# Late-image tail of the combine step: four separate y slots in arena_a, output summed in place in x1_all, and half-image output stores

A Trainium2 kernel in raw Bass, reviewed for correctness before it was run.

## The reference

~~~python
import numpy as np
import jax
import jax.numpy as jnp
def _softmax(x, axis=-1):
    return jax.nn.softmax(x, axis=axis)
def _gelu(x):
    return jax.nn.gelu(x, approximate=True)
def _silu(x):
    return jax.nn.silu(x)
def _sigmoid(x):
    return jax.nn.sigmoid(x)
def _layernorm(x, axis=-1, eps=1e-05):
    m = jnp.mean(x, axis=axis, keepdims=True)
    v = jnp.var(x, axis=axis, keepdims=True)
    return (x - m) / jnp.sqrt(v + eps)
def _scatter_add(tgt, idx, src, axis=0):
    return tgt.at[idx].add(src)
def _segment_sum(src, seg, n):
    return jax.ops.segment_sum(src, seg, n)
kernel_name = 'mk_metaformer_d1_conv_nchw512_r4_e4b340'
def setup_inputs(seed: int=0):
    np.random.seed(seed)
    _w = jnp.asarray
    def _rec_inputs():
        import jax
        import jax.numpy as jnp
        _gk = jax.random.key(seed)
        x = 7.22e-05 + 1 * jax.random.normal(jax.random.fold_in(_gk, 1), (16, 128, 32, 32), jnp.float32)
        return x
    x = _rec_inputs()
    def _L0_conv_setup():
        import jax, jax.numpy as jnp
        import numpy as np
        NUM_HEADS = 8
        HEAD_SIZE = 16
        N_EMBED = 128
        key = jax.random.key(seed)
        ks = jax.random.split(key, 6)
        B, C, H, W = (16, N_EMBED, 32, 32)
        x = jax.random.normal(ks[0], (B, C, H, W), dtype=jnp.float32)
        s = 1.0 / np.sqrt(N_EMBED)
        Wq = jax.random.normal(ks[1], (NUM_HEADS, N_EMBED, HEAD_SIZE), dtype=jnp.float32) * s
        Wk = jax.random.normal(ks[2], (NUM_HEADS, N_EMBED, HEAD_SIZE), dtype=jnp.float32) * s
        Wv = jax.random.normal(ks[3], (NUM_HEADS, N_EMBED, HEAD_SIZE), dtype=jnp.float32) * s
        Wproj = jax.random.normal(ks[4], (NUM_HEADS * HEAD_SIZE, N_EMBED), dtype=jnp.float32) * s
        bproj = jax.random.normal(ks[5], (N_EMBED,), dtype=jnp.float32) * 0.01
        return {'x': x, 'Wq': Wq, 'Wk': Wk, 'Wv': Wv, 'Wproj': Wproj, 'bproj': bproj}
    _L0_conv_all = _L0_conv_setup()
    _L0_conv_in = {k: v for k, v in _L0_conv_all.items() if k in ('Wq', 'Wk', 'Wv', 'Wproj', 'bproj')}
    del _L0_conv_all
    def _L0_ffn_setup():
        import jax, jax.numpy as jnp
        import numpy as np
        MIN_EXPERT_CAPACITY = 4
        EPS = 1e-09
        CAPACITY_FACTOR = 2.0
        def cumsum_exclusive(t, axis):
            return jnp.cumsum(t, axis=axis) - t
        def safe_one_hot(idx, depth):
            return jax.nn.one_hot(idx, depth + 1)[..., :depth]
        def top2_gating(x, w_gating):
            b, n, d = x.shape
            e = w_gating.shape[-1]
            raw_gates = jax.nn.softmax(jnp.einsum('bnd,de->bne', x, w_gating), axis=-1)
            gate_1 = jnp.max(raw_gates, axis=-1)
            index_1 = jnp.argmax(raw_gates, axis=-1)
            mask_1 = jax.nn.one_hot(index_1, e, dtype=raw_gates.dtype)
            gates_without_top1 = raw_gates * (1.0 - mask_1)
            gate_2 = jnp.max(gates_without_top1, axis=-1)
            index_2 = jnp.argmax(gates_without_top1, axis=-1)
            mask_2 = jax.nn.one_hot(index_2, e, dtype=raw_gates.dtype)
            denom = gate_1 + gate_2 + EPS
            gate_1 = gate_1 / denom
            gate_2 = gate_2 / denom
            density_1 = jnp.mean(mask_1, axis=-2)
            density_1_proxy = jnp.mean(raw_gates, axis=-2)
            loss = jnp.mean(density_1_proxy * density_1) * float(e * e)
            capacity = max(min(n, int(n * 2 * CAPACITY_FACTOR / e)), MIN_EXPERT_CAPACITY)
            cap_f = float(capacity)
            pos1 = cumsum_exclusive(mask_1, axis=-2) * mask_1
            mask_1 = mask_1 * (pos1 < cap_f).astype(mask_1.dtype)
            mask_1_count = jnp.sum(mask_1, axis=-2, keepdims=True)
            mask_1_flat = jnp.sum(mask_1, axis=-1)
            pos1 = jnp.sum(pos1, axis=-1)
            gate_1 = gate_1 * mask_1_flat
            pos2 = (cumsum_exclusive(mask_2, axis=-2) + mask_1_count) * mask_2
            mask_2 = mask_2 * (pos2 < cap_f).astype(mask_2.dtype)
            mask_2_flat = jnp.sum(mask_2, axis=-1)
            pos2 = jnp.sum(pos2, axis=-1)
            gate_2 = gate_2 * mask_2_flat
            combine = gate_1[..., None, None] * mask_1_flat[..., None, None] * jax.nn.one_hot(index_1, e, dtype=x.dtype)[..., None] * safe_one_hot(pos1.astype(jnp.int32), capacity)[..., None, :] + gate_2[..., None, None] * mask_2_flat[..., None, None] * jax.nn.one_hot(index_2, e, dtype=x.dtype)[..., None] * safe_one_hot(pos2.astype(jnp.int32), capacity)[..., None, :]
            dispatch = (combine > 0).astype(combine.dtype)
            return (dispatch, combine, loss)
        key = jax.random.key(seed)
        k_x, k_g, k_w1, k_w2 = jax.random.split(key, 4)
        b, n, d, e, h = (2, 1024, 128, 16, 512)
        x = jax.random.normal(k_x, (b, n, d), dtype=jnp.float32)
        w_gating = jax.random.normal(k_g, (d, e), dtype=jnp.float32) / np.sqrt(d)
        w1 = jax.random.normal(k_w1, (e, d, h), dtype=jnp.float32) / np.sqrt(d)
        w2 = jax.random.normal(k_w2, (e, h, d), dtype=jnp.float32) / np.sqrt(h)
        return {'x': x, 'w_gating': w_gating, 'w1': w1, 'w2': w2}
    _L0_ffn_all = _L0_ffn_setup()
    _L0_ffn_in = {k: v for k, v in _L0_ffn_all.items() if k in ('w_gating', 'w1', 'w2')}
    del _L0_ffn_all
    return {'x': x, 'L0_conv_Wq': _L0_conv_in['Wq'], 'L0_conv_Wk': _L0_conv_in['Wk'], 'L0_conv_Wv': _L0_conv_in['Wv'], 'L0_conv_Wproj': _L0_conv_in['Wproj'], 'L0_conv_bproj': _L0_conv_in['bproj'], 'L0_ffn_w_gating': _L0_ffn_in['w_gating'], 'L0_ffn_w1': _L0_ffn_in['w1'], 'L0_ffn_w2': _L0_ffn_in['w2']}
def reference(x, L0_conv_Wq, L0_conv_Wk, L0_conv_Wv, L0_conv_Wproj, L0_conv_bproj, L0_ffn_w_gating, L0_ffn_w1, L0_ffn_w2):
    import jax
    import jax.numpy as jnp
    def _L0_conv_ref(x, Wq, Wk, Wv, Wproj, bproj):
        import jax, jax.numpy as jnp
        import numpy as np
        NUM_HEADS = 8
        HEAD_SIZE = 16
        N_EMBED = 128
        B, C, H, W = x.shape
        T = H * W
        xs = jnp.reshape(x, (B, T, C))
        q = jnp.einsum('btc,hcd->bhtd', xs, Wq)
        k = jnp.einsum('btc,hcd->bhtd', xs, Wk)
        v = jnp.einsum('btc,hcd->bhtd', xs, Wv)
        scale = 1.0 / jnp.sqrt(jnp.asarray(HEAD_SIZE, dtype=x.dtype))
        scores = jnp.einsum('bhtd,bhsd->bhts', q, k) * scale
        att = jax.nn.softmax(scores, axis=-1)
        out = jnp.einsum('bhts,bhsd->bhtd', att, v)
        out = jnp.transpose(out, (0, 2, 1, 3)).reshape(B, T, -1)
        out = out @ Wproj + bproj
        return jnp.reshape(out, (B, C, H, W))
    def _L0_ffn_ref(x, w_gating, w1, w2):
        import jax, jax.numpy as jnp
        import numpy as np
        MIN_EXPERT_CAPACITY = 4
        EPS = 1e-09
        CAPACITY_FACTOR = 2.0
        def cumsum_exclusive(t, axis):
            return jnp.cumsum(t, axis=axis) - t
        def safe_one_hot(idx, depth):
            return jax.nn.one_hot(idx, depth + 1)[..., :depth]
        def top2_gating(x, w_gating):
            b, n, d = x.shape
            e = w_gating.shape[-1]
            raw_gates = jax.nn.softmax(jnp.einsum('bnd,de->bne', x, w_gating), axis=-1)
            gate_1 = jnp.max(raw_gates, axis=-1)
            index_1 = jnp.argmax(raw_gates, axis=-1)
            mask_1 = jax.nn.one_hot(index_1, e, dtype=raw_gates.dtype)
            gates_without_top1 = raw_gates * (1.0 - mask_1)
            gate_2 = jnp.max(gates_without_top1, axis=-1)
            index_2 = jnp.argmax(gates_without_top1, axis=-1)
            mask_2 = jax.nn.one_hot(index_2, e, dtype=raw_gates.dtype)
            denom = gate_1 + gate_2 + EPS
            gate_1 = gate_1 / denom
            gate_2 = gate_2 / denom
            density_1 = jnp.mean(mask_1, axis=-2)
            density_1_proxy = jnp.mean(raw_gates, axis=-2)
            loss = jnp.mean(density_1_proxy * density_1) * float(e * e)
            capacity = max(min(n, int(n * 2 * CAPACITY_FACTOR / e)), MIN_EXPERT_CAPACITY)
            cap_f = float(capacity)
            pos1 = cumsum_exclusive(mask_1, axis=-2) * mask_1
            mask_1 = mask_1 * (pos1 < cap_f).astype(mask_1.dtype)
            mask_1_count = jnp.sum(mask_1, axis=-2, keepdims=True)
            mask_1_flat = jnp.sum(mask_1, axis=-1)
            pos1 = jnp.sum(pos1, axis=-1)
            gate_1 = gate_1 * mask_1_flat
            pos2 = (cumsum_exclusive(mask_2, axis=-2) + mask_1_count) * mask_2
            mask_2 = mask_2 * (pos2 < cap_f).astype(mask_2.dtype)
            mask_2_flat = jnp.sum(mask_2, axis=-1)
            pos2 = jnp.sum(pos2, axis=-1)
            gate_2 = gate_2 * mask_2_flat
            combine = gate_1[..., None, None] * mask_1_flat[..., None, None] * jax.nn.one_hot(index_1, e, dtype=x.dtype)[..., None] * safe_one_hot(pos1.astype(jnp.int32), capacity)[..., None, :] + gate_2[..., None, None] * mask_2_flat[..., None, None] * jax.nn.one_hot(index_2, e, dtype=x.dtype)[..., None] * safe_one_hot(pos2.astype(jnp.int32), capacity)[..., None, :]
            dispatch = (combine > 0).astype(combine.dtype)
            return (dispatch, combine, loss)
        dispatch, combine, loss = top2_gating(x, w_gating)
        expert_inputs = jnp.einsum('bnd,bnec->ebcd', x, dispatch)
        hidden = jax.nn.relu(jnp.einsum('ebcd,edh->ebch', expert_inputs, w1))
        expert_outputs = jnp.einsum('ebch,ehd->ebcd', hidden, w2)
        output = jnp.einsum('ebcd,bnec->bnd', expert_outputs, combine)
        return output
    def _gn(v, G=32, eps=1e-05):
        B_, C_, H_, W_ = v.shape
        g = v.reshape(B_, G, C_ // G, H_, W_)
        m = jnp.mean(g, axis=(2, 3, 4), keepdims=True)
        s = jnp.var(g, axis=(2, 3, 4), keepdims=True)
        return ((g - m) / jnp.sqrt(s + eps)).reshape(v.shape)
    def _ln_c(v, eps=1e-06):
        m = jnp.mean(v, axis=1, keepdims=True)
        s = jnp.var(v, axis=1, keepdims=True)
        return (v - m) / jnp.sqrt(s + eps)
    def _ln_t(v, eps=1e-05):
        m = jnp.mean(v, axis=-1, keepdims=True)
        s = jnp.var(v, axis=-1, keepdims=True)
        return (v - m) / jnp.sqrt(s + eps)
    def _to_tokens(v):
        B_, C_, H_, W_ = v.shape
        return v.reshape(B_, C_, H_ * W_).transpose(0, 2, 1)
    def _from_tokens(t, like):
        B_, C_, H_, W_ = like.shape
        return t.transpose(0, 2, 1).reshape(B_, C_, H_, W_)
    x = x + _L0_conv_ref(_ln_c(x), L0_conv_Wq, L0_conv_Wk, L0_conv_Wv, L0_conv_Wproj, L0_conv_bproj)
    t = _to_tokens(x)
    t = t + _L0_ffn_ref(_ln_t(t), L0_ffn_w_gating, L0_ffn_w1, L0_ffn_w2)
    x = _from_tokens(t, x)
    return x
_drawn_inputs = setup_inputs
def setup_inputs(seed=0):
    import zlib
    import numpy as np
    out = dict(_drawn_inputs(seed))
    spreads = {}
    factors = {'L0_conv_bproj': 5.471}
    for name, (base, spread) in spreads.items():
        noise = np.random.default_rng([zlib.crc32(name.encode()), seed]).standard_normal(out[name].shape)
        drawn = base * np.exp(spread * noise) if base else spread * noise
        out[name] = jnp.asarray(drawn.astype(out[name].dtype))
    for name, factor in factors.items():
        out[name] = (out[name] * factor).astype(out[name].dtype)
    return out
~~~

## The kernel before

This version passed the check below.

Parts that the change does not touch are left out, as marked.

~~~python
from contextlib import ExitStack
import concourse.bass as bass
from concourse import mybir
FP32 = mybir.dt.float32
F32R = mybir.dt.float32r
BF16 = mybir.dt.bfloat16
I32 = mybir.dt.int32
ALU = mybir.AluOpType
ACT = mybir.ActivationFunctionType
AX = mybir.AxisListType
P = 128
B, C, T = 16, 128, 1024
H, D = 8, 16
HG = 4
G = H // HG
TB = T // P
HALF = T // 2
SCALE = 1.0 / float(D) ** 0.5
LN1_EPS, LN2_EPS = 1e-6, 1e-5
STAGES = G * 2
UNITS = TB * HG
SLOTS = STAGES * UNITS
LEAD = 45
MSLOT = 24
RING = 3
PRING = 16
NORMS = 14
BUSY = (3, 4, 5, 6, 7, 18, 19, 20, 21)
WEIGH_AT = [None] * UNITS
for _n in range(-1, UNITS // 4 - 1):
    WEIGH_AT[4 * _n + 6 if _n else 7] = _n
Q_PART = (0, 0, 1)
K_PART = (0, 1, 0)
STACK = 16 * len(Q_PART)
STACK_MOVES = 2 * len(Q_PART) * 2
MPARTS = 2
SIDES = 2
LAYERS = HG // SIDES
SIDE = P // SIDES
MROWS = MPARTS * HG
MAX_ROWS = SIDE - MPARTS
E = 16
HID = 512
HC = HID // P
CAP = T * 2 * 2 // E
GATE_EPS = 1e-9
REG = B * T + P
ROWW = C + 4
SKIP = 1 << 20
BLOCKS = 2 * B * T // P + E
XR = 8
WR = 4
WLEAD = 3
TAB_STEPS = 25
EARLY = 12
EARLY_BLOCKS = EARLY * 2 * T // P + E
EARLY_ROUND = EARLY_BLOCKS // XR + 1
ROUNDS = BLOCKS // XR
ROUTE_A, ROUTE_B = 23, 30
def wait(eng, sem, value):
    if isinstance(value, int) and value <= 0:
        return
    eng.wait_ge(sem, value)
def wait_apart(eng, passed, sem, value):
    wait(eng, sem, value)
    if not isinstance(value, int):
        eng.sem_inc(passed, 1)
def ring_free(n):
    return n - RING + 1 if n % SLOTS >= SLOTS % RING else n - SLOTS % RING + 1
def norms_before(b, s):
    return NORMS * b + (-4, 0, 3, 6, 10)[s + 1]
def metaformer(nc, x, wq, wk, wv, wproj, bproj, wgate, w1, w2, out):
    ctx = ExitStack()
    with ctx:
        def sb(name, shape, dt=FP32):
            return ctx.enter_context(nc.sbuf_tensor("sb_" + name, shape, dt))
        def sem(name):
            return ctx.enter_context(nc.semaphore(name))
        x_v = x.rearrange("b c h w -> b c (h w)")
        out_v = out.rearrange("b c h w -> b c (h w)")
        sorted_rows = nc.dram_tensor("sorted_rows", (E * REG + P, ROWW), FP32, kind="Internal").ap()
        expert_out = nc.dram_tensor("expert_out", (2 * B * T, C), FP32, kind="Internal").ap()
        w2_dram = nc.dram_tensor("w2_dram", (E, HID, C), FP32, kind="Internal").ap()
        table_dram = nc.dram_tensor("table_dram", (2, 3 * P), I32, kind="Internal").ap()
        arena_a = sb("arena_a", [P, PRING * HALF])
        probs = arena_a[:, :].rearrange("p (u t) -> p u t", u=PRING)
        w1_all = arena_a[:, :].rearrange("p (e h) -> p e h", e=E)
        late_y = arena_a[:, 0:4 * T].rearrange("p (s k j d) -> p s k j d", s=2, k=2, j=TB)
        late_o = arena_a[:, 4 * T:6 * T].rearrange("p (s t) -> p s t", s=2)
        arena_b = sb("arena_b", [P, 2 * G * LAYERS * T], F32R)
        stacks = arena_b[:, :].rearrange("p (o g l t) -> p o g l t", o=2, g=G, l=LAYERS)
        stacks_f = arena_b[:, :].bitcast(FP32).rearrange("p (o g l t) -> p o g l t", o=2, g=G, l=LAYERS)
        qs, ks = stacks[:, 0], stacks[:, 1]
        w2_all = arena_b[:, :].bitcast(FP32).rearrange("p (e c d) -> p e c d", e=E, c=HC)
        arena_c = sb("arena_c", [P, 4 * T + 2 * T])
        parts = arena_c[:, 0:4 * T].rearrange("p (o l t) -> p o l t", o=2, l=2)
        parts_r = arena_c[:, 0:4 * T].bitcast(F32R).rearrange("p (o l t) -> p o l t", o=2, l=2)
        att = arena_c[:, 4 * T:5 * T]
        o_n = arena_c[:, 5 * T:6 * T].rearrange("p (s n d) -> p s n d", s=2, n=HALF // 32)
        at = 0
        def cut(n):
            nonlocal at
            at += n
            return arena_c[:, at - n:at]
        w1_blk = cut(WR * HID).rearrange("p (s h) -> p s h", s=WR)
        w2_blk = cut(WR * HID).rearrange("p (s h) -> p s h", s=WR)
        hid = cut(2 * HID).rearrange("p (s h) -> p s h", s=2)
        x1_all = sb("x1_all", [P, B, T])
        x_in = sb("x_in", [P, T])
        xt = sb("xt", [P, TB, P])
        res = sb("res", [P, T])
        x1 = res
        tok = sb("tok", [P, TB, P])
        rows = sb("rows", [P, 2, TB, ROWW])
        rows_i = rows[:, :, :, :].rearrange("p k j w -> p (k j w)").bitcast(I32).rearrange(
            "p (k j w) -> p k j w", k=2, j=TB)
        v_st = sb("v_st", [P, TB, H, D])
        v_rows = v_st[:, :, :, :].rearrange("p j h d -> p j (h d)")
        flat_rows = rows[:, :, :, :].rearrange("p k j w -> p (k j w)")
        arena_d = sb("arena_d", [P, TB * H * 32])
        v_pad = arena_d[:, :].rearrange("p (j h d) -> p j h d", j=TB, h=H)
        blk_in = arena_d[:, 0:XR * ROWW].rearrange("p (s w) -> p s w", s=XR)
        blk_y = arena_d[:, XR * ROWW:XR * ROWW + WR * P].rearrange("p (s d) -> p s d", s=WR)
        blk_xt = arena_d[:, XR * ROWW + WR * P:XR * ROWW + (WR + 2) * P].rearrange("p (s d) -> p s d", s=2)
        blk_dest = arena_d[:, XR * ROWW + (WR + 2) * P:XR * ROWW + (WR + 2) * P + WR].bitcast(I32)
        o_t = sb("o_t", [P, HALF // 32, 32])
        o_rec = sb("o_rec", [P, HALF // 32])
        m_red = sb("m_red", [P, 2, UNITS])
        m_neg = sb("m_neg", [P, 2, HG * HG])
        m_parts_f = sb("m_parts", [P, HG, SIDES, MPARTS, LAYERS])
        m_parts = m_parts_f[:, :, :, :, :].rearrange("p t s a l -> p (t s a l)").bitcast(F32R).rearrange(
            "p (t s a l) -> p t s a l", t=HG, s=SIDES, a=MPARTS)
        m_row = sb("m_row", [P, HALF])
        stats = sb("stats", [P, 2, TB, 6])
        mean_var = sb("mean_var", [P, 2, TB, 2])
# ... lines 136 to 146 left out
        totals = counts[:, TB * 3 * E:].rearrange("p (m e) -> p m e", m=3)
        small = sb("small", [P, 12, TB])
        kept_n = sb("kept_n", [P, E])
        base2 = sb("base2", [P, E])
        base = sb("base", [P, E])
        early_base = sb("early_base", [P, E])
        dest_f = sb("dest_f", [P, TB, 2])
        place = sb("place", [P, 2, TB], I32)
        pad_row = sb("pad_row", [P, ROWW])
        pad_place = sb("pad_place", [P, E], I32)
        blk_f = sb("blk_f", [P, 8 * E + 12 * E + 9])
        blk_n = sb("blk_n", [P, 2 * E], I32)
        blk_i = sb("blk_i", [P, 2, 3], I32)
        table = x_in[0:1, 0:6 * P].bitcast(I32).rearrange("o (n b) -> o n b", n=2)
        ident = sb("ident", [P, P])
        ident_b = sb("ident_b", [P, P], BF16)
        ones_b = sb("ones_b", [P, P], BF16)
        tri_b = sb("tri_b", [P, P], BF16)
        mean_m = tok[:, 0, :]
        neg_half = sb("neg_half", [P, TB])
        e_rev = sb("e_rev", [P, TB, E])
        reg_base = sb("reg_base", [P, E])
        part_no = sb("part_no", [P, 1])
        blk_no = sb("blk_no", [P, 3])
        ones_e = sb("ones_e", [P, E])
        iota_i = tok[:, 1:3, :].rearrange("p j c -> p (j c)").bitcast(I32)
        wq_in = o_t[:, 0:8, :].rearrange("p n d -> p (n d)").rearrange("p (o h d) -> p o h d", o=2, h=H)
        wq_r = sb("wq_r", [P, 2, P])
        wv_sb = sb("wv_sb", [P, H, D])
        wp_sb = sb("wp_sb", [P, C])
        bias = sb("bias", [P, C])
        wg_sb = sb("wg_sb", [P, E])
        wg_c = sb("wg_c", [P, E])
        banks = ctx.enter_context(nc.psum_tensor("banks", [P, 8, HALF], FP32))
        ps_score, ps_max = banks[:, 0:RING], banks[:, RING:2 * RING]
        ps_pv, misc = banks[:, 6], banks[:, 7]
        ps_h, ps_xt = banks[:, 0:2], banks[:, 6:8]
        ps_o = [banks[:, 2 + s % 2, s // 2 * P:(s // 2 + 1) * P] for s in range(WR)]
        def y_of(b, k):
            if b >= EARLY:
                return late_y[:, b % 2, k]
            if b % 2 == 0:
                return (tok, xt)[k][:, :, :]
            return v_rows if k == 0 else flat_rows[:, 0:T].rearrange("p (j d) -> p j d", j=TB)
        def o_of(b):
            if b >= EARLY:
                return late_o[:, b % 2, :]
            return res[:, :] if b % 2 == 0 else flat_rows[:, T:2 * T]
        def ps_y(b, half):
            return banks[:, 2 * (b % 2) + half, :] if b >= EARLY else banks[:, 4 + half, :]
        setup = sem("setup")
        key_rows = sem("key_rows")
        w2_copied_out = sem("w2_copied_out")
        setup_v = sem("setup_v")
        weights_in = sem("weights_in")
        wg_mean = sem("wg_mean")
        x_loaded = sem("x_loaded")
        res_loaded = sem("res_loaded")
        xt_psum = sem("xt_psum")
        xt_copied = sem("xt_copied")
        ln1_stats = sem("ln1_stats")
        ln1_scale = sem("ln1_scale")
        xt_normed = sem("xt_normed")
        qk_psum = sem("qk_psum")
        qk_copied = sem("qk_copied")
        qk_parts = sem("qk_parts")
        stacked = [[sem(f"stacked{g}_{l}") for l in range(LAYERS)] for g in range(G)]
        v_psum = sem("v_psum")
        v_copied = sem("v_copied")
        v_placed = sem("v_placed")
        max_ready = sem("max_ready")
        max_taken = sem("max_taken")
        m_ready = sem("m_ready")
        m_split = sem("m_split")
        m_psum = sem("m_psum")
        m_copied = sem("m_copied")
        m_loaded = sem("m_loaded")
        scores_ready = sem("scores_ready")
        exp_done = sem("exp_done")
        pv_done = sem("pv_done")
        norm_steps = sem("norm_steps")
        pj_psum = sem("pj_psum")
        res_ready = sem("res_ready")
        x1_ready = sem("x1_ready")
        x1_stored = sem("x1_stored")
        tt_psum = sem("tt_psum")
        tok_copied = sem("tok_copied")
# ... lines 234 to 272 left out
        y_summed = sem("y_summed")
        yt_psum = sem("yt_psum")
        out_ready = sem("out_ready")
        out_stored = [sem(f"out_stored{s}") for s in range(2)]
        gp_passed = sem("gp_passed")
        sp_passed = sem("sp_passed")
        dve_passed = sem("dve_passed")
        SETUP = 19
        SETUP_IDENT = 2
        KEY_ROWS = 2 * SIDES
        WEIGHTS = (2 + 1 + H + 1 + 1) * 16
        STACKED = STACK_MOVES * 16
        block = ctx.enter_context(nc.Block())
        @block.sync
        def _(sp):
            def load_x(b):
                wait_apart(sp, sp_passed, xt_psum, 2 * b)
                sp.dma_start(x_in[:, :], x_v[b] if isinstance(b, int) else x_v[bass.ds(b, 1)].rearrange(
                    "a c t -> (a c) t")).then_inc(x_loaded, 16)
            def load_res(b):
                wait_apart(sp, sp_passed, x1_stored, 16 * b)
                wait_apart(sp, sp_passed, lg_psum, b)
                wait_apart(sp, sp_passed, tt_psum, 2 * b)
                sp.dma_start(res[:, :], x_v[b] if isinstance(b, int) else x_v[bass.ds(b, 1)].rearrange(
                    "a c t -> (a c) t")).then_inc(res_loaded, 16)
            def stack(b, g, l, moves, unit):
# ... lines 299 to 306 left out
            def load_m(b, s):
                g, half = s % STAGES // 2, s % 2
                wait_apart(sp, sp_passed, m_copied, STAGES * b + s + 1)
                for side in range(SIDES):
                    to = SIDE * side + MAX_ROWS
                    sp.dma_start(stacks_f[to:to + MPARTS, 0, g, :, half * HALF:(half + 1) * HALF],
                                 m_row[MPARTS * LAYERS * side:MPARTS * LAYERS * (side + 1), :]).then_inc(m_loaded, 16)
            def store_x1(b):
                wait_apart(sp, sp_passed, x1_ready, 2 * (b + 1))
                dst = x1_all[:, b, :] if isinstance(b, int) else x1_all[:, bass.ds(b, 1), :].rearrange(
                    "p a t -> p (a t)")
                sp.dma_start(dst, x1[:, :]).then_inc(x1_stored, 16)
# ... lines 319 to 350 left out
                load_m(b, 3)
                if not last:
                    stack(b + 1, 0, 1, every[9:], at + 90)
                    load_m(b, 4)
            for b in range(B):
                batch(b, b == 0, b == B - 1)
            sp.wait_ge(pv_done, 32 * B)
            sp.wait_ge(scattered, 256 * (B - 1))
            sp.dma_start(w1_all, w1.rearrange("e d h -> d e h")).then_inc(w1_loaded, 16)
            sp.wait_ge(w2_copied_out, 16)
            sp.dma_start(w2_all, w2_dram.rearrange("e (c p) d -> p e c d", p=P)).then_inc(w2_loaded, 16)
            store_x1(B - 1)
            sp.wait_ge(setup, SETUP)
            sp.dma_start(sorted_rows[E * REG:E * REG + P, :], pad_row[:, :]).then_inc(pads_written, 16)
            pad_regs = [sp.alloc_register(f"pad{e}") for e in range(E // 2)]
            def pad_half(half):
                sp.reg_load(pad_regs, pad_place[0:1, half * E // 2:(half + 1) * E // 2])
                for reg in pad_regs:
                    row = sp.snap(reg, min_val=0, max_val=E * REG)
                    sp.dma_start(sorted_rows[bass.ds(row, P), :], pad_row[:, :]).then_inc(pads_written, 16)
            sp.wait_ge(pads_ready, 1)
            pad_half(0)
            sp.wait_ge(tab_steps, TAB_STEPS)
            for n in range(2):
                sp.dma_start(table_dram[n].rearrange("(p c) -> p c", p=P), blk_i[:, n, :]).then_inc(tab_out, 16)
            pad_half(1)
            sp.wait_ge(tab_out, 32)
            sp.dma_start(table[:, :, :], table_dram.rearrange("(o n) b -> o n b", o=1)).then_inc(tab_in, 16)
            sp.wait_ge(tab_in, 16)
            sp.wait_ge(scattered, 256 * B)
            sp.wait_ge(pads_written, 16 * (E + 1))
            sp.wait_ge(pj_psum, 2 * B)
            def load_block(r, s):
                i = XR * r + s
                row = sp.value_load(table[0:1, 1, i:i + 1] if isinstance(i, int) else table[0:1, 1, bass.ds(i, 1)],
                                    min_val=0, max_val=E * REG)
                wait_apart(sp, sp_passed, y_scaled, i - XR + 1)
                wait_apart(sp, sp_passed, dest_copied, i - XR + 1)
                sp.dma_start(blk_in[:, s, :], sorted_rows[bass.ds(row, P), :]).then_inc(blk_loaded[s], 16)
            def load_y(b):
                wait(sp, yt_psum, 2 * (b - 1) if b < EARLY else 2 * (b - 1) if b > EARLY + 1 else 0)
                for k in range(2):
                    sp.dma_start(y_of(b, k), expert_out[k * B * T + b * T:k * B * T + (b + 1) * T, :].rearrange(
                        "(j p) d -> p j d", p=P)).then_inc(y_loaded[b % 2], 16)
            def store_out(b):
                wait(sp, out_ready, 2 * (b + 1))
                sp.dma_start(out_v[b], o_of(b)).then_inc(out_stored[b % 2], 16)
            for s in range(XR):
                load_block(0, s)
            with sp.Fori(1, EARLY_ROUND) as r:
                for s in range(XR):
                    load_block(r, s)
            for r in range(EARLY_ROUND, ROUNDS):
                b = 2 * (r - EARLY_ROUND)
                for s in range(XR):
                    load_block(r, s)
                    if s == 4 and b < EARLY:
                        for t in range(WR):
                            sp.wait_ge(y_stored[t], 16 * EARLY_BLOCKS // WR)
                        load_y(b)
                    if s == 5 and 0 < b <= EARLY:
                        store_out(b - 2)
                    if s == 7 and b < EARLY:
                        load_y(b + 1)
                    if s == 1 and b >= 4:
                        store_out(b - 3)
            store_out(EARLY - 1)
            for s in range(WR):
                sp.wait_ge(y_stored[s], 16 * (BLOCKS // WR))
            for b in range(EARLY, B):
                load_y(b)
                if b > EARLY:
                    store_out(b - 1)
            store_out(B - 1)
            for s in range(2):
                sp.wait_ge(out_stored[s], 16 * (B // 2))
        @block.gpsimd
        def _(gp):
            n = 0
            def step(inst):
                nonlocal n
                n += 1
                inst.then_inc(setup, 1)
            def eye(view, pattern, cm, base_, op, fill):
                gp.wait_ge(setup, n)
                step(nc.gpsimd.affine_select(out=view, in_=view, compare_op=op, fill=fill, base=base_,
                                             pattern=pattern, channel_multiplier=cm))
            step(nc.gpsimd.memset(ident[:, :], 0.0))
            eye(ident[:, :], [[-1, P]], 1, 0, ALU.not_equal, 1.0)
            step(nc.gpsimd.memset(ident_b[:, :], 0.0))
            eye(ident_b[:, :], [[-1, P]], 1, 0, ALU.not_equal, 1.0)
            step(nc.gpsimd.memset(ones_b[:, :], 1.0))
            step(nc.gpsimd.memset(tri_b[:, :], 1.0))
            eye(tri_b[:, :], [[1, P]], -1, 0, ALU.is_gt, 0.0)
            step(nc.gpsimd.memset(mean_m[:, :], 1.0 / C))
            step(nc.gpsimd.memset(v_pad[:, :, :, :], 1.0))
            step(nc.gpsimd.memset(rows[:, :, :, C + 2:ROWW], 0.0))
            step(nc.gpsimd.memset(neg_half[:, :], -0.5))
            step(nc.gpsimd.memset(ones_e[:, :], 1.0))
            step(nc.gpsimd.memset(pad_row[:, :], 0.0))
            gp.wait_ge(setup, n)
            step(nc.gpsimd.memset(pad_row[:, C:C + 1].bitcast(I32), SKIP))
            at_i = 0
            gp.wait_ge(setup, n)
            for pattern, start, cm, num in (
                ([[0, TB], [-1, E]], E, 0, TB * E), ([[REG, E]], 0, 0, E),
                ([[P, TB], [B * T, 2]], 0, 1, TB * 2), ([[0, 1]], 0, 1, 1), ([[1, 3]], 0, 3, 3),
            ):
                step(nc.gpsimd.iota(iota_i[:, at_i:at_i + num], pattern=pattern, base=start, channel_multiplier=cm))
                at_i += num
            assert n == SETUP, n
            gp.wait_ge(setup, n)
            nc.gpsimd.memset(stacks_f[SIDE + 32:2 * SIDE, 0, :, :, :], 0.0).then_inc(key_rows, 1)
            nc.gpsimd.memset(stacks_f[SIDE + 32:2 * SIDE, 1, :, :, :], 1.0).then_inc(key_rows, 1)
            gp.wait_ge(key_rows, KEY_ROWS)
            def ln_factors(b, which, eps, stats_done, done):
# ... lines 467 to 480 left out
            def split_qk(b, i):
                o, half = i // 2, i % 2
                cols = slice(half * HALF, (half + 1) * HALF)
                wait_apart(gp, gp_passed, qk_copied, 4 * b + i + 1)
                nc.gpsimd.tensor_scalar(parts_r[:, o, 0, cols], parts[:, o, 1, cols], 1.0, 0.0, ALU.mult,
                                        ALU.add).then_inc(qk_parts, 1)
                wait_apart(gp, gp_passed, qk_parts, 8 * b + 2 * i + 1)
                nc.gpsimd.tensor_tensor(out=parts_r[:, o, 1, cols], in0=parts[:, o, 1, cols],
                                        in1=parts[:, o, 0, cols], op=ALU.subtract).then_inc(qk_parts, 1)
            def place_v(b, g):
                wait_apart(gp, gp_passed, v_copied, 2 * (b + 1))
# ... lines 492 to 505 left out
            def fold(out, tile, op, step, after):
                n, src = E // 2, tile
                while n:
                    dst = folds[:, :, 0:n] if n > 1 else out.unsqueeze(2)
                    step(nc.gpsimd.tensor_tensor(out=dst, in0=src[:, :, 0:n], in1=src[:, :, n:2 * n], op=op))
                    src = folds
# ... lines 512 to 514 left out
            def place_rows(b):
# ... lines 516 to 521 left out
                def over(t):
                    return t.unsqueeze(1).to_broadcast([P, TB, E])
                m1, m2, m2s = (masks[:, :, i, :] for i in range(3))
                wait_apart(gp, gp_passed, cs_taken, b + 1)
# ... lines 526 to 567 left out
            def keep_counts():
                wait(gp, route_b, ROUTE_B * EARLY)
                nc.gpsimd.tensor_copy(early_base[:, :], base[:, :]).then_inc(early_counted, 1)
            def place_first(b):
# ... lines 572 to 616 left out
            def batch(b, first, last):
                at = SLOTS * b
                rest = range(8, 16) if b > 1 else range(0)
                for n in rest[:1]:
                    scatter(b - 2, n, at + 1)
# ... lines 622 to 635 left out
                if not first:
                    place_rows(b - 1)
                    if b == EARLY:
                        keep_counts()
                    for n in range(16 if last else 8):
                        scatter(b - 1, n, at + 96 + (2 if last else 4) * n)
            for b in range(B):
                batch(b, b == 0, b == B - 1)
# ... lines 644 to 658 left out
        def _(act):
# ... lines 660 to 670 left out
            def copy_qk(b, i):
                o, half = i // 2, i % 2
                wait(act, qk_psum, 4 * b + i + 1)
                if i == 0:
                    for g in range(G):
                        for l in range(LAYERS):
                            wait(act, stacked[g][l], STACKED * b)
                nc.scalar.activation(parts[:, o, 1, half * HALF:(half + 1) * HALF], misc[:, :],
                                     ACT.Copy).then_inc(qk_copied, 1)
            def copy_v(b, half):
# ... lines 681 to 697 left out
            def copy_rows(b, half):
                wait(act, rows_normed, TB * (b + 1))
                wait(act, scattered, 256 * b)
                js = slice(4 * half, 4 * half + 4)
                nc.scalar.activation(rows[:, 1, js, 0:C], rows[:, 0, js, 0:C], ACT.Copy).then_inc(rows_copied, 1)
            def copy_counts(b):
# ... lines 704 to 790 left out
        def _(dve):
# ... lines 792 to 816 left out
            def divide(b, s, step):
# ... lines 818 to 825 left out
                if step == 2:
                    nc.vector.tensor_tensor(out=o_n[:, half, :, D * g:D * (g + 1)], in0=o_t[:, :, 0:D],
                                            in1=o_rec[:, :].unsqueeze(2).to_broadcast([P, HALF // 32, D]),
                                            op=ALU.mult).then_inc(norm_steps, 1)
                if step == 3 and g == G - 1:
                    wait(dve, pj_psum, 2 * b if s >= 0 else 2 * (b - 1))
                    nc.vector.transpose(att[:, half * HALF:(half + 1) * HALF],
                                        o_n[:, half, :, :].rearrange("p n d -> p (n d)")).then_inc(norm_steps, 1)
            def norm_stats(b, which, copied, done, j):
                src = xt if which == 0 else tok
                wait(dve, copied, 2 * b + j // 4 + 1)
                nc.vector.bn_stats(stats[:, which, j, :], src[:, j, :]).then_inc(done, 1)
# ... lines 838 to 841 left out
            def add_residual(b, half):
                cols = slice(half * HALF, (half + 1) * HALF)
                wait(dve, pj_psum, 2 * b + half + 1)
                wait(dve, res_ready, b + 1)
                nc.vector.tensor_tensor(out=x1[:, cols], in0=misc[:, :], in1=res[:, cols],
                                        op=ALU.add).then_inc(x1_ready, 1)
            def wide(t, n=E):
                return t.unsqueeze(2).to_broadcast([P, TB, n])
            def choose(b):
                count = [0]
# ... lines 852 to 959 left out
            for i in range(4):
                o, half = i // 2, i % 2
                cols = slice(half * HALF, (half + 1) * HALF)
                dve.wait_ge(qk_copied, i + 1)
                nc.vector.tensor_copy(parts_r[:, o, 0, cols], parts[:, o, 1, cols]).then_inc(qk_parts, 1)
                dve.wait_ge(qk_parts, 2 * i + 1)
                nc.vector.tensor_tensor(out=parts_r[:, o, 1, cols], in0=parts[:, o, 1, cols], in1=parts[:, o, 0, cols],
                                        op=ALU.subtract).then_inc(qk_parts, 1)
            for m in range(LEAD):
# ... lines 969 to 1059 left out
            def three(t):
                return t.unsqueeze(1).to_broadcast([P, 3, 2 * E])
            dve.wait_ge(early_counted, 1)
            tab(nc.vector.tensor_tensor(out=counted[:, 0, :], in0=early_base[:, :], in1=reg_base[:, :], op=ALU.subtract))
# ... lines 1064 to 1076 left out
            tab(nc.vector.tensor_tensor(out=begin, in0=both_n, in1=begin, op=ALU.subtract))
            tab(nc.vector.tensor_tensor(out=le, in0=three(ends),
                                        in1=blk_no[:, :].unsqueeze(2).to_broadcast([P, 3, 2 * E]), op=ALU.is_le))
            tab(nc.vector.tensor_reduce(out=e_of, in_=le, axis=AX.X, op=ALU.add))
            tab(nc.vector.tensor_tensor(out=lb, in0=le, in1=three(begin), op=ALU.mult))
            tab(nc.vector.tensor_reduce(out=before_of, in_=lb, axis=AX.X, op=ALU.add))
            tab(nc.vector.tensor_tensor(out=row_of, in0=blk_no[:, :], in1=before_of, op=ALU.subtract))
            tab(nc.vector.tensor_scalar(row_of, row_of, float(P), None, ALU.mult))
            tab(nc.vector.tensor_scalar(before_of, e_of, float(E), -float(E), ALU.is_ge, ALU.mult))
            tab(nc.vector.tensor_tensor(out=e_of, in0=e_of, in1=before_of, op=ALU.add))
            tab(nc.vector.tensor_scalar(before_of, e_of, float(REG), None, ALU.mult))
            tab(nc.vector.tensor_tensor(out=row_of, in0=row_of, in1=before_of, op=ALU.add))
            tab(nc.vector.tensor_scalar(row_of, row_of, 0.0, None, ALU.max))
            tab(nc.vector.tensor_scalar(blk_i[:, 1, :], row_of, float(E * REG), None, ALU.min))
            tab(nc.vector.tensor_scalar(blk_i[:, 0, :], e_of, float(E - 1), None, ALU.min))
            assert tabs == TAB_STEPS, tabs
            dve.wait_ge(tab_in, 16)
            dve.wait_ge(w1_loaded, 16)
            dve.wait_ge(w2_loaded, 16)
            dve.wait_ge(pj_psum, 2 * B)
            e_regs = [dve.alloc_register(f"expert{s}") for s in range(XR)]
            def experts_of(i):
                dve.reg_load(e_regs, table[0:1, 0, i:i + XR] if isinstance(i, int) else table[0:1, 0, bass.ds(i, XR)])
                return [dve.snap(reg, min_val=0, max_val=E - 1) for reg in e_regs]
            def copy_weights(i, s, e):
                wait(dve, hid_psum, i - WR + 1)
                nc.vector.tensor_copy(w1_blk[:, s % WR, :], w1_all[:, bass.ds(e, 1), :].rearrange(
                    "p a h -> p (a h)")).then_inc(w1_copied, 1)
                wait(dve, y_psum, i - WR + 1)
                nc.vector.tensor_copy(w2_blk[:, s % WR, :], w2_all[:, bass.ds(e, 1), :, :].rearrange(
                    "p a c d -> p (a c d)")).then_inc(w2_copied, 1)
            def copy_dest(r, s):
                wait(dve, y_stored[s % WR], 16 * (XR // WR * r + s // WR))
                wait(dve, blk_loaded[s], 16 * (r + 1))
                nc.vector.tensor_copy(blk_dest[:, s % WR:s % WR + 1], blk_in[:, s, C:C + 1].bitcast(I32)).then_inc(dest_copied, 1)
            def sum_y(b):
                wait(dve, y_loaded[b % 2], 32 * (b // 2 + 1))
                nc.vector.tensor_tensor(out=y_of(b, 0), in0=y_of(b, 0), in1=y_of(b, 1),
                                        op=ALU.add).then_inc(y_summed, 1)
            def add_x1(b, half):
                wait(dve, out_stored[b % 2], 16 * (b // 2))
                wait(dve, yt_psum, 2 * b + half + 1)
                cols = slice(half * HALF, (half + 1) * HALF)
                nc.vector.tensor_tensor(out=o_of(b)[:, cols], in0=ps_y(b, half), in1=x1_all[:, b, cols],
                                        op=ALU.add).then_inc(out_ready, 1)
            def blocks(r, count, images=None):
                experts = experts_of(XR * r + WLEAD)
                for s in range(XR):
                    if s < count:
                        copy_weights(XR * r + s + WLEAD, s + WLEAD, experts[s])
                    copy_dest(r, s)
                    if images is not None:
                        if s == 0:
                            sum_y(images)
                        if s == 3:
                            add_x1(images, 0)
                            sum_y(images + 1)
                        if s == 4:
                            add_x1(images, 1)
                        if s == 6:
                            add_x1(images + 1, 0)
                        if s == 7:
                            add_x1(images + 1, 1)
            experts = experts_of(0)
            for s in range(WLEAD):
                copy_weights(s, s, experts[s])
            blocks(0, XR)
            with dve.Fori(1, EARLY_ROUND) as r:
                blocks(r, XR)
            dve.wait_ge(x1_stored, 16 * B)
            for r in range(EARLY_ROUND, ROUNDS):
                b = 2 * (r - EARLY_ROUND)
                blocks(r, XR if r < ROUNDS - 1 else XR - WLEAD, b if b < EARLY else None)
            sum_y(EARLY)
            for b in range(EARLY, B):
                if b + 1 < B:
                    sum_y(b + 1)
                for half in range(2):
                    add_x1(b, half)
        @block.tensor
        def _(pe):
# ... lines 1158 to 1181 left out
            def max_unit(b, m):
# ... lines 1183 to 1185 left out
                side, kh, t, l = u % SIDES, u // SIDES % 2, u // (2 * SIDES) % 4, u // (8 * SIDES)
                rows_of = slice(SIDE * side, SIDE * side + MAX_ROWS)
                if u % (8 * SIDES) == 0 and half == 0:
                    wait(pe, stacked[g][l], STACKED * (bb + 1))
                wait(pe, max_taken, SLOTS * b + ring_free(m))
                nc.tensor.matmul(ps_max[:, m % SLOTS % RING, :],
                                 qs[rows_of, g, l, half * HALF + t * P:half * HALF + (t + 1) * P],
                                 ks[rows_of, g, l, kh * HALF:(kh + 1) * HALF], start=True,
                                 stop=True).then_inc(max_ready, 1)
            def rows_of_maxima(b, s):
# ... lines 1196 to 1202 left out
            def score_unit(b, u):
# ... lines 1204 to 1206 left out
                l, side = h // SIDES, h % SIDES
                rows_of = slice(SIDE * side, SIDE * (side + 1))
                if u % UNITS == 0:
                    wait(pe, m_loaded, 16 * SIDES * (STAGES * b + s + 1))
                wait(pe, exp_done, SLOTS * b + ring_free(u))
                nc.tensor.matmul(ps_score[:, u % RING, :], ks[rows_of, g, l, i * P:(i + 1) * P],
                                 qs[rows_of, g, l, half * HALF:(half + 1) * HALF], start=True,
                                 stop=True).then_inc(scores_ready, 1)
            def weigh(b, n):
# ... lines 1216 to 1354 left out
            def transpose_y(b):
                wait(pe, y_summed, b + 1)
                for half in range(2):
                    if b >= EARLY:
                        wait(pe, out_ready, 2 * b - 4 + half + 1 if b > EARLY + 1 else 2 * EARLY)
                    else:
                        wait(pe, out_ready, 2 * b - 2 + half + 1)
                    for j in range(TB // 2):
                        last = nc.tensor.transpose(ps_y(b, half)[:, j * P:(j + 1) * P],
                                                   y_of(b, 0)[:, TB // 2 * half + j, :], ident[:, :])
                    last.then_inc(yt_psum, 1)
            pe.wait_ge(cs_taken, B)
            transpose_block(0, 0)
# ... lines 1368 to 1372 left out
            for r in range(EARLY_ROUND, ROUNDS):
                b = 2 * (r - EARLY_ROUND)
                for s in range(XR):
                    block_steps(r, s, False, r == ROUNDS - 1 and s == XR - 1)
                    if s in (3, 6) and b < EARLY:
                        transpose_y(b + s // 4)
            outputs(BLOCKS - 1, XR - 1)
            pe.wait_ge(hid_done, BLOCKS)
            pe.wait_ge(y_scaled, BLOCKS)
            for b in range(EARLY, B):
                transpose_y(b)
_INS = ['x', 'L0_conv_Wq', 'L0_conv_Wk', 'L0_conv_Wv', 'L0_conv_Wproj', 'L0_conv_bproj', 'L0_ffn_w_gating',
        'L0_ffn_w1', 'L0_ffn_w2']
_OUTS = [((16, 128, 32, 32), 'float32')]
def kernel(**inputs):
# ... lines 1388 to 1393 left out
    for name in _INS:
        a = _np.ascontiguousarray(inputs[name])
        arrays[f"in_{name}_dram"] = a
        args.append(nc.dram_tensor(f"in_{name}_dram", a.shape, _mybir.dt.from_np(a.dtype), kind="ExternalInput").ap())
    for i, (shape, dtype) in enumerate(_OUTS):
        dt = _mybir.dt.from_np(_np.dtype(dtype))
        args.append(nc.dram_tensor(f"out_{i}_dram", shape, dt, kind="ExternalOutput").ap())
    metaformer(nc, *args)
    r = _run(nc, [arrays], core_ids=[0])
    got = tuple(r.results[0][f"out_{i}_dram"] for i in range(len(_OUTS)))
    return got[0]
~~~

## The change

The last four images (b from EARLY to B-1) no longer share two y slots. Once all expert blocks are stored, the whole of arena_a is free, so each image gets its own pair of y tiles and all eight loads can be issued at once. The residual sum goes in place into `x1_all`, so no output slot has to be waited for. Each half of an image is stored as soon as it is summed, to shorten the end of the kernel.

~~~diff
--- before.py
+++ after.py
@@ -84,10 +84,9 @@
         table_dram = nc.dram_tensor("table_dram", (2, 3 * P), I32, kind="Internal").ap()
         arena_a = sb("arena_a", [P, PRING * HALF])
         probs = arena_a[:, :].rearrange("p (u t) -> p u t", u=PRING)
         w1_all = arena_a[:, :].rearrange("p (e h) -> p e h", e=E)
-        late_y = arena_a[:, 0:4 * T].rearrange("p (s k j d) -> p s k j d", s=2, k=2, j=TB)
-        late_o = arena_a[:, 4 * T:6 * T].rearrange("p (s t) -> p s t", s=2)
+        late_y = arena_a[:, :].rearrange("p (s k j d) -> p s k j d", s=B - EARLY, k=2, j=TB)
         arena_b = sb("arena_b", [P, 2 * G * LAYERS * T], F32R)
         stacks = arena_b[:, :].rearrange("p (o g l t) -> p o g l t", o=2, g=G, l=LAYERS)
         stacks_f = arena_b[:, :].bitcast(FP32).rearrange("p (o g l t) -> p o g l t", o=2, g=G, l=LAYERS)
         qs, ks = stacks[:, 0], stacks[:, 1]
@@ -183,15 +182,15 @@
         ps_h, ps_xt = banks[:, 0:2], banks[:, 6:8]
         ps_o = [banks[:, 2 + s % 2, s // 2 * P:(s // 2 + 1) * P] for s in range(WR)]
         def y_of(b, k):
             if b >= EARLY:
-                return late_y[:, b % 2, k]
+                return late_y[:, b - EARLY, k]
             if b % 2 == 0:
                 return (tok, xt)[k][:, :, :]
             return v_rows if k == 0 else flat_rows[:, 0:T].rearrange("p (j d) -> p j d", j=TB)
         def o_of(b):
             if b >= EARLY:
-                return late_o[:, b % 2, :]
+                return x1_all[:, b, :]
             return res[:, :] if b % 2 == 0 else flat_rows[:, T:2 * T]
         def ps_y(b, half):
             return banks[:, 2 * (b % 2) + half, :] if b >= EARLY else banks[:, 4 + half, :]
         setup = sem("setup")
@@ -387,9 +386,10 @@
                 wait_apart(sp, sp_passed, y_scaled, i - XR + 1)
                 wait_apart(sp, sp_passed, dest_copied, i - XR + 1)
                 sp.dma_start(blk_in[:, s, :], sorted_rows[bass.ds(row, P), :]).then_inc(blk_loaded[s], 16)
             def load_y(b):
-                wait(sp, yt_psum, 2 * (b - 1) if b < EARLY else 2 * (b - 1) if b > EARLY + 1 else 0)
+                if b < EARLY:
+                    wait(sp, yt_psum, 2 * (b - 1))
                 for k in range(2):
                     sp.dma_start(y_of(b, k), expert_out[k * B * T + b * T:k * B * T + (b + 1) * T, :].rearrange(
                         "(j p) d -> p j d", p=P)).then_inc(y_loaded[b % 2], 16)
             def store_out(b):
@@ -418,13 +418,15 @@
             for s in range(WR):
                 sp.wait_ge(y_stored[s], 16 * (BLOCKS // WR))
             for b in range(EARLY, B):
                 load_y(b)
-                if b > EARLY:
-                    store_out(b - 1)
-            store_out(B - 1)
+            for b in range(EARLY, B):
+                for half in range(2):
+                    cols = slice(half * HALF, (half + 1) * HALF)
+                    sp.wait_ge(out_ready, 2 * b + half + 1)
+                    sp.dma_start(out_v[b, :, cols], o_of(b)[:, cols]).then_inc(out_stored[b % 2], 16)
             for s in range(2):
-                sp.wait_ge(out_stored[s], 16 * (B // 2))
+                sp.wait_ge(out_stored[s], 16 * (B // 2) + 16 * (B - EARLY) // 2)
         @block.gpsimd
         def _(gp):
             n = 0
             def step(inst):
@@ -1113,9 +1115,10 @@
                 wait(dve, y_loaded[b % 2], 32 * (b // 2 + 1))
                 nc.vector.tensor_tensor(out=y_of(b, 0), in0=y_of(b, 0), in1=y_of(b, 1),
                                         op=ALU.add).then_inc(y_summed, 1)
             def add_x1(b, half):
-                wait(dve, out_stored[b % 2], 16 * (b // 2))
+                if b < EARLY:
+                    wait(dve, out_stored[b % 2], 16 * (b // 2))
                 wait(dve, yt_psum, 2 * b + half + 1)
                 cols = slice(half * HALF, (half + 1) * HALF)
                 nc.vector.tensor_tensor(out=o_of(b)[:, cols], in0=ps_y(b, half), in1=x1_all[:, b, cols],
                                         op=ALU.add).then_inc(out_ready, 1)
~~~

## The check

The check is the build for the chip, then a run in the instruction-level simulator with its race detector on. The run must end, and the outputs must be finite and agree with the reference within bounds. The ways it can end:

A. it passes
B. a data race: two accesses to the same memory (SBUF, PSUM or DRAM) that nothing orders, a PSUM bank conflict among them
C. a semaphore race: a wait that different increments can meet, or an increment or clear that is not ordered with a wait and can change what the wait sees
D. deadlock or hang: instructions wait on each other for ever, whether the build finds the cycle, the simulator stops, or the run times out
E. NaN or inf turns up in an output or on the way
F. wrong values: finite, but they differ from the reference by more than the check allows
G. a read of memory that was never written or still holds another tile's data, or an access out of bounds
H. the build refuses the kernel: no space, an operand or instruction that the hardware rules do not allow, or a check of the builder such as low-precision accumulation
I. the chip stops the program with an error

## The review, before the run

**Sizes and views.** `arena_a` has PRING*HALF = 16*512 = 8192 columns. The new `late_y` needs 4*2*8*128 = 8192, so it fits exactly. `late_y[:, b - EARLY, k]` uses indices 0 to 3. `o_of(b)[:, cols]` and `out_v[b, :, cols]` are both [128, 512]. Safe.

**arena_a against w1_all.** The loads now overwrite all of `w1_all`, including columns that earlier stayed untouched. SP first waits `y_stored[s]` for `16 * (BLOCKS // WR)` on all four semaphores. A stored block has been through its matmuls, which need its weight copies. Weight copies total exactly BLOCKS, because the last round passes `XR - WLEAD`. No DVE read of `w1_all` remains. Safe.

**x1_all in place.** The output has the same shape and addresses as `in1`. DVE waits `x1_stored, 16 * B` before the unrolled rounds. Each half store waits `out_ready, 2 * b + half + 1`, and DVE raises `out_ready` in order. The slot is never written again, so dropping the `out_stored` wait in `add_x1` is safe for the data.

**PSUM.** `transpose_y` and `ps_y` are unchanged. Images 14 and 15 take the banks of 12 and 13 only after `out_ready` 25, 26 and 27, 28. Safe.

**out_stored counts.** Each parity gets 6 early stores, 96, plus 2 late images * 2 halves * 16 = 64, so 160. The last wait is 128 + 16*4//2 = 160. The largest early wait is 80 (b = 10, 11), met long before any late store. Only the full total is waited for afterwards. Safe.

**y_loaded.** This is the weak place. There are still two semaphores, chosen by `b % 2`, though there are now four slots. `load_y` issues two DMAs of +16 on `y_loaded[b % 2]`. The old wait on `yt_psum` at `2 * (b - 1)` did two jobs. It freed the y slot, and it held load b until image b-2 had been transposed, hence until DVE had passed the b-2 `y_loaded` wait. New slots replace only the first job.

With numbers, for parity 0:
- Images 0, 2, ..., 10 leave `y_loaded[0]` at 6*32 = 192, and `store_out(EARLY - 1)` proves those waits are past.
- SP then issues loads 12, 13, 14 and 15 with no wait between them.
- `sum_y(12)` waits for 32*7 = 224. Four DMAs can supply those 32: two from image 12 and two from image 14.
- Both DMAs of 14, or one of each, or partial counts from all four, reach 224 while part of image 12 is still in flight.

Parity 1 is the same with images 13 and 15. The waits at 256 for 14 and 15 need every increment and are sound.

Issue order on SP does not close this. The Trainium skill's page "DMA: Bandwidth & Descriptors" says completion is not FIFO per issuing engine and asks for one semaphore per in-flight slot, not one per stream. The rest of the kernel follows that: `blk_loaded[s]`, `y_stored[s]` and `stacked[g][l]` are separate, and early loads keep the `yt_psum` wait.

The consequence is also a data hazard: `sum_y(12)` may read `late_y` slot 0 while its DMA writes it. The root is a wait that different increments can meet, so a semaphore check should name it first. If the simulator completes one queue's DMAs in order, values come out right, and only a detector that assumes queue order would pass it.

**Deadlock.** All counts are reachable and the late loads wait for nothing downstream. None seen.

**Numerics.** Same sums, same order, fp32. No change.

Least trust: `load_y` for b >= EARLY together with `y_loaded[b % 2]` in `sum_y`.

A 14%, B 10%, C 71%, D 1%, E 0.5%, F 1%, G 1%, H 1%, I 0.5%

Forecast: C

## The result

The version failed with a semaphore race.

~~~text
SemaphoreRace: DVE (I-21378) waits for semaphore $188 y_loaded0 >= 224, which can be met by SP (I-4103) (incremented it to 208), SP (I-4104) (incremented it to 224) and also by SP (I-4107) (incremented it to 240), SP (I-4108) (incremented it to 256): on hardware the wait may pass after either.
~~~

## The repair

A later version passed the same check. Against the failing version:

~~~diff
--- before.py
+++ after.py
@@ -263,18 +263,19 @@
         w1_copied = sem("w1_copied")
         w2_copied = sem("w2_copied")
         hid_psum = sem("hid_psum")
         hid_done = sem("hid_done")
         y_psum = sem("y_psum")
         dest_copied = sem("dest_copied")
         y_scaled = sem("y_scaled")
         y_stored = [sem(f"y_stored{s}") for s in range(WR)]
         y_loaded = [sem(f"y_loaded{s}") for s in range(2)]
+        late_loaded = [sem(f"late_loaded{s}") for s in range(B - EARLY)]
         y_summed = sem("y_summed")
         yt_psum = sem("yt_psum")
         out_ready = sem("out_ready")
         out_stored = [sem(f"out_stored{s}") for s in range(2)]
         gp_passed = sem("gp_passed")
         sp_passed = sem("sp_passed")
         dve_passed = sem("dve_passed")
         SETUP = 19
         SETUP_IDENT = 2
@@ -385,19 +386,20 @@
                                     min_val=0, max_val=E * REG)
                 wait_apart(sp, sp_passed, y_scaled, i - XR + 1)
                 wait_apart(sp, sp_passed, dest_copied, i - XR + 1)
                 sp.dma_start(blk_in[:, s, :], sorted_rows[bass.ds(row, P), :]).then_inc(blk_loaded[s], 16)
             def load_y(b):
                 if b < EARLY:
                     wait(sp, yt_psum, 2 * (b - 1))
                 for k in range(2):
                     sp.dma_start(y_of(b, k), expert_out[k * B * T + b * T:k * B * T + (b + 1) * T, :].rearrange(
-                        "(j p) d -> p j d", p=P)).then_inc(y_loaded[b % 2], 16)
+                        "(j p) d -> p j d", p=P)).then_inc(
+                            y_loaded[b % 2] if b < EARLY else late_loaded[b - EARLY], 16)
             def store_out(b):
                 wait(sp, out_ready, 2 * (b + 1))
                 sp.dma_start(out_v[b], o_of(b)).then_inc(out_stored[b % 2], 16)
             for s in range(XR):
                 load_block(0, s)
             with sp.Fori(1, EARLY_ROUND) as r:
                 for s in range(XR):
                     load_block(r, s)
             for r in range(EARLY_ROUND, ROUNDS):
@@ -1106,19 +1108,22 @@
                     "p a h -> p (a h)")).then_inc(w1_copied, 1)
                 wait(dve, y_psum, i - WR + 1)
                 nc.vector.tensor_copy(w2_blk[:, s % WR, :], w2_all[:, bass.ds(e, 1), :, :].rearrange(
                     "p a c d -> p (a c d)")).then_inc(w2_copied, 1)
             def copy_dest(r, s):
                 wait(dve, y_stored[s % WR], 16 * (XR // WR * r + s // WR))
                 wait(dve, blk_loaded[s], 16 * (r + 1))
                 nc.vector.tensor_copy(blk_dest[:, s % WR:s % WR + 1], blk_in[:, s, C:C + 1].bitcast(I32)).then_inc(dest_copied, 1)
             def sum_y(b):
-                wait(dve, y_loaded[b % 2], 32 * (b // 2 + 1))
+                if b < EARLY:
+                    wait(dve, y_loaded[b % 2], 32 * (b // 2 + 1))
+                else:
+                    dve.wait_ge(late_loaded[b - EARLY], 32)
                 nc.vector.tensor_tensor(out=y_of(b, 0), in0=y_of(b, 0), in1=y_of(b, 1),
                                         op=ALU.add).then_inc(y_summed, 1)
             def add_x1(b, half):
                 if b < EARLY:
                     wait(dve, out_stored[b % 2], 16 * (b // 2))
                 wait(dve, yt_psum, 2 * b + half + 1)
                 cols = slice(half * HALF, (half + 1) * HALF)
                 nc.vector.tensor_tensor(out=o_of(b)[:, cols], in0=ps_y(b, half), in1=x1_all[:, b, cols],
                                         op=ALU.add).then_inc(out_ready, 1)
~~~

## Which parts matter

Each of these was run through the same check:

- only the part of the repair at lines 272 to 272 (from `y_summed = sem("y_summed")`) of the failing version: failed with a semaphore race, as before
- the repair without its part at lines 394 to 394 (from `"(j p) d -> p j d", p=P)).then_inc(y_loaded[b % 2], 16)`) of the failing version: deadlocked ("DeadlockException: Deadlock detected! / simulate(): machine quiescent with 17 timeline(s) still parked — deadlock: /   core 0 I-21378: parked on SemWait { wait: SyncWait { sync_type: semaphore, id: 190, ant_name: Some("late_loaded0"), wait_mode: sem_ge_imm, wait_value: Some(32), wait_reg: None }, receive_overhead_ns: 7 }")
- the repair without its part at lines 1115 to 1115 (from `wait(dve, y_loaded[b % 2], 32 * (b // 2 + 1))`) of the failing version: deadlocked ("DeadlockException: Deadlock detected! / simulate(): machine quiescent with 17 timeline(s) still parked — deadlock: /   core 0 I-21378: parked on SemWait { wait: SyncWait { sync_type: semaphore, id: 188, ant_name: Some("y_loaded0"), wait_mode: sem_ge_imm, wait_value: Some(224), wait_reg: None }, receive_overhead_ns: 7 }")

## Why

**The fault.** The change gives each late image its own slot (`return late_y[:, b - EARLY, k]`) and reduces the wait before the load to `if b < EARLY:` / `wait(sp, yt_psum, 2 * (b - 1))`. The loads still raise one of two semaphores, `.then_inc(y_loaded[b % 2], 16)`, and `sum_y` still waits on it for `32 * (b // 2 + 1)`.

**The arithmetic.** Images 0, 2, ..., 10 add 2 * 16 each, so `y_loaded[0]` stands at 192 before the late loads. `store_out(EARLY - 1)` waits for `out_ready` 24, so every early `sum_y` has already passed its wait.

SP then issues loads 12, 13, 14 and 15, two DMAs each, with no wait between them. Image 12 is counted as taking `y_loaded0` to 208 and 224, and image 14 as taking it to 240 and 256. Those are the four increments in the message. SP numbers I-4103, I-4104, I-4107 and I-4108 leave two instructions for image 13 in between.

The wait for 224 is that of `sum_y(12)`: 32 * (12 // 2 + 1) = 224. All four DMAs may be in flight when DVE waits, and 32 increments from any mixture of them satisfy it. That is what the tool reports.

**What the old line held.** Before the change, load 14 waited for `yt_psum` 26, which means that 13 images had been transposed. Image 12's transpose needs `y_summed` 13, so DVE had already passed the 224 wait. Load 15 waited for 28, which did the same for image 13. The wait freed a slot and also kept the semaphore to one unconsumed image. Extra slots replaced only the first job.

**The repair.** It has three parts:
- `late_loaded = [sem(f"late_loaded{s}") for s in range(B - EARLY)]` declares one semaphore per late image.
- `load_y` raises `late_loaded[b - EARLY]` for late images.
- `sum_y` waits `dve.wait_ge(late_loaded[b - EARLY], 32)`.

Each new semaphore receives 2 * 16 = 32 in all and is waited for at 32. The wait therefore needs every increment of that image and no other. This cures the ordering rather than silencing the check, because `sum_y` can no longer pass before both of its tiles have landed.

The part runs agree:
- The declaration alone leaves the same race.
- Without the new increment, DVE parks on `late_loaded0` at 32, which nothing raises.
- Without the new wait, DVE parks on `y_loaded0` at 224, because that semaphore now stops at 192.

The increment and the wait must therefore move together, and the declaration only gives them something to use.

**What has nothing to do with it.** The repair leaves several parts of the change untouched, and the version passed with them: the full-width `late_y`, the in-place output in `x1_all`, the half-image stores and the final `out_stored` total of 160.

**Not settled.** The message names only `y_loaded0`. By the same arithmetic images 13 and 15 have the fault on `y_loaded1`, but no run shows it. Whether a data race on `late_y` would also be reported is not shown. Restoring the old `yt_psum` wait for loads 14 and 15 would also order the increments (not run).

## On a chip

It could do harm. The Trainium skill's page "DMA: Bandwidth & Descriptors" says that each DMA engine posts its own +1, and that two DMAs in flight on one semaphore let a wait pass early, with stale data observed on trn2. Here eight engines finishing all four DMAs give 8 * 4 = 32 while the other eight still owe image 12, so `sum_y(12)` could add old `arena_a` bytes and later be written over; this kernel was not run on a chip.

## The review in hindsight

The forecast was right, and so was the place. The deciding step was asking what the dropped `yt_psum` wait had done: "The old wait on `yt_psum` at `2 * (b - 1)` did two jobs." Counting from 192 to 224 with four DMAs in flight then gave the same wait and the same increments that the tool printed.

There is a real flaw in the list of ways to reach 224. "Both DMAs of 14" or "one of each", finishing in full while part of image 12 is still in flight, is not possible on the chip by the page the review cites. Both sides of these copies have 128 partitions outermost, so every load uses all 16 engines. An engine's semaphore write lands only after that engine's earlier writes. The partial counts are the case that does harm, and the review listed them as well.

The sentence "The rest of the kernel follows that" is also too broad: `out_stored` is still shared by several late stores in flight, and those are safe because, once they are issued, only its full total is waited for; the early waits on it come with one store in flight per semaphore.

## What to carry to other kernels

When a change adds buffers and drops the wait that protected their reuse, check whether that wait also kept a shared DMA semaphore to one unconsumed load. For each intermediate wait value, list every DMA on that semaphore that can be in flight. If more increments are possible than the wait asks for, and no wait holds the later DMAs back until the counted ones have landed, give each slot its own semaphore, wait only for the full total, or put such a wait back. Move the increment and the wait together: either one alone deadlocked here.
